# A change to a kernel

A Trainium2 kernel in Tile for eight cores. Each change is traced through the code before it is run; then its result is given, and at the end why.

## The inputs

From the reference program:

~~~python
kernel_name = 'mk_conv_seq_d2_conv_nchw256_17440b'
~~~

The reference program's inputs, by name, type and shape, before any split over the cores:

~~~text
x: bfloat16 [2, 256, 64, 64]
L0_conv_w_qkv: bfloat16 [768, 256]
L0_conv_w_proj: bfloat16 [256, 256]
L1_conv_g_w: bfloat16 [256, 256]
L1_conv_g_b: bfloat16 [256]
L1_conv_theta_w: bfloat16 [64, 64]
L1_conv_theta_b: bfloat16 [64]
L1_conv_phi_w: bfloat16 [64, 192]
L1_conv_phi_b: bfloat16 [64]
L1_conv_W_w: bfloat16 [256, 256]
L1_conv_W_b: bfloat16 [256]
L1_conv_bn_gamma: bfloat16 [256]
L1_conv_bn_beta: bfloat16 [256]
L1_conv_bn_mean: bfloat16 [256]
L1_conv_bn_var: bfloat16 [256]
~~~

## The kernel

This version passes the check below. Lines that stand in the diff are not repeated here, as marked.

~~~python
from concourse import bass, mybir
# ... lines 2 to 14 stand in the diff
    def __init__(self, tc, ins, outs):
        self.tc, self.nc, self.ins, self.out = tc, tc.nc, ins, outs[0]
    def open_pools(self, stack):
        tc = self.tc
        self.cp = stack.enter_context(tc.sbuf_pool(name="const", bufs=1))
        self.wp = stack.enter_context(tc.sbuf_pool(name="work", bufs=2))
        self.pp = stack.enter_context(tc.sbuf_pool(name="pexp", bufs=5))
        self.sp = stack.enter_context(tc.psum_pool(name="spsum", bufs=2))
        self.ap = stack.enter_context(tc.psum_pool(name="acc", bufs=1))
# ... lines 24 to 29 stand in the diff
        pid = nc.sync.partition_id()
        self.xs = [[cp.tile([128, 2, 1024], BF, name=f"x{b}_{j}") for j in range(4)] for b in range(2)]
        xv = [x[b].rearrange("(hf p) h w -> p hf (h w)", hf=2) for b in range(2)]
        def ldx(b, j, lo, hi, eng):
            eng.dma_start(out=self.xs[b][j][:, :, lo:hi], in_=xv[b][:, :, 1024 * j + lo:1024 * j + hi])
        w3 = cp.tile([96, 256], BF, name="w3")
        self.w3 = w3
        wq = ins["L0_conv_w_qkv"].rearrange("(t h r) c -> t h r c", t=3, h=8)
        ldx(0, 0, 0, 512, nc.scalar)
        for t in range(3):
# ... lines 40 to 46 stand in the diff
        nc.sync.dma_start(out=self.vt[12:13, 0:64], in_=ins["L1_conv_phi_b"].rearrange("(a p) -> a p", a=1))
        nc.sync.dma_start(out=self.vt[12:13, 64:128], in_=ins["L1_conv_theta_b"].rearrange("(a p) -> a p", a=1))
        def nat(nm):
            t = cp.tile([128, 2, 256], BF, name="n_" + nm)
            nc.sync.dma_start(out=t[:], in_=ins[nm].rearrange("(a p) c -> p a c", a=2))
            return t
        self.wp_n, self.g_n, self.W_n = nat("L0_conv_w_proj"), nat("L1_conv_g_w"), nat("L1_conv_W_w")
        self.pt_n = cp.tile([128, 256], BF, name="pt_n")
        nc.gpsimd.memset(self.pt_n[:], 0.0)
        nc.sync.dma_start(out=self.pt_n[0:64, 64:256], in_=ins["L1_conv_phi_w"][:, :])
        nc.sync.dma_start(out=self.pt_n[64:128, 0:64], in_=ins["L1_conv_theta_w"][:, :])
        for j in range(4):
            ldx(1, j, 0, 1024, nc.sync)
        self.xo = [cp.tile([128, 2, 4, 128], BF, name=f"xo{b}") for b in range(2)]
        for b in range(2):
            for hf in range(2):
                src = x[b].rearrange("(hf p) h w -> p hf (h w)", hf=2)[:, hf].rearrange("p (e r t) -> p e r t", e=4, r=8)
                nc.sync.dma_start(out=self.xo[b][:, hf, :, :], in_=src[:, :, bass.ds(pid, 1), :].rearrange("p e r t -> p e (r t)"))
    def tiles(self):
        cp, nc = self.cp, self.nc
        self.ident = cp.tile([128, 128], BF, name="ident")
        make_identity(nc, self.ident[:])
# ... lines 69 to 105 stand in the diff
        vT = T([128, 13], "vT", F32)
        self.vT = vT
        ps = self.scr([128, 16], BF)
        nc.tensor.transpose(ps[:, 0:13], self.vt[:, :], self.ident[0:13, 0:13])
        nc.vector.tensor_copy(out=vT[:], in_=ps[:, 0:13])
# ... lines 111 to 139 stand in the diff
                    nc.tensor.transpose(ps[:, ch, 128 * oh:128 * oh + 128], src[:, oh, 128 * ch:128 * ch + 128], self.ident[:])
            nc.vector.tensor_copy(out=dst[:], in_=ps[:])
            yield
        self.ptT = T([128, 2, 128], "ptT")
        ps = self.scr([128, 2, 128], BF)
        for ch in range(2):
            nc.tensor.transpose(ps[:, ch, :], self.pt_n[:, 128 * ch:128 * ch + 128], self.ident[:])
        nc.vector.tensor_copy(out=self.ptT[:], in_=ps[:])
        yield
        ps = self.scr([128, 2])
        for oh in range(2):
            for ch in range(2):
# ... lines 152 to 256 stand in the diff
        nc.vector.tensor_scalar(out=nm[:], in0=m[:], scalar1=-1.0, scalar2=None, op0=ALU.mult)
        ps = self.scr([128, 512])
# ... lines 259 to 375 stand in the diff
        for v in gen:
            yield v
def kernel(tc, ins, outs):
    from contextlib import ExitStack
    k = Kernel(tc, ins, outs)
# ... lines 381 to 392 stand in the diff
~~~

## The check

Each version is built for the chip and then run in the instruction-level simulator with its race detector on. The run must end, and the outputs must be finite and agree with the reference within bounds. A version can fail by a data race, a semaphore race, a deadlock, NaN or inf, wrong values, a read of memory that it has not written, or a refusal by the build. The simulator fills memory that was never written with NaN and refuses most reads of bytes that still belong to an earlier tile. Tile gives a tile its slot at its first write; tiles of one tag take their slots in the order in which the code first writes them, while other ready work may be reordered; a deadlock over slots is found when the kernel is built.

## Change 1, to the kernel above

~~~diff
--- before.py
+++ after.py
@@ -2,13 +2,16 @@
 from concourse.masks import make_identity
 BF = mybir.dt.bfloat16
 F32 = mybir.dt.float32
+I32 = mybir.dt.int32
+U16 = mybir.dt.uint16
 ACTF = mybir.ActivationFunctionType
 ALU = mybir.AluOpType
 AX = mybir.AxisListType
 ENG = mybir.EngineType
 GROUPS = [list(range(8))]
 SCALE = 32.0 ** -0.5
-PAYW = 324
+SAFE = 40.0
+SUPERS = [(0, 1, 2), (3, 4, 5), (6, 7)]
 def input_shard_spec():
     return {}
 class Kernel:
@@ -24,6 +27,10 @@
         self.rp = stack.enter_context(tc.psum_pool(name="scr", bufs=1))
     def scr(self, shape, dt=F32):
         return self.rp.tile(shape, dt, tag="scr", name="scr")
+    def stile(self):
+        return self.sp.tile([128, 3, 512], F32, tag="s", name="s")
+    def ptile(self):
+        return self.pp.tile([128, 3, 512], BF, tag="p", name="p")
     def loads(self):
         nc, cp, ins = self.nc, self.cp, self.ins
         x = ins["x"]
@@ -40,7 +47,7 @@
             nc.sync.dma_start(out=w3[32 * t:32 * t + 32, :], in_=wq[t, bass.ds(pid, 1), :, :].rearrange("h r c -> (h r) c"))
         ldx(0, 0, 512, 1024, nc.scalar)
         for j in range(1, 4):
-            ldx(0, j, 0, 1024, nc.sync if j % 2 else nc.scalar)
+            ldx(0, j, 0, 1024, nc.sync)
         self.vt = cp.tile([13, 128], BF, name="vt")
         for i, nm in enumerate(["g_b", "W_b", "bn_gamma", "bn_beta", "bn_mean", "bn_var"]):
             nc.sync.dma_start(out=self.vt[2 * i:2 * i + 2, :], in_=ins["L1_conv_" + nm].rearrange("(a p) -> a p", a=2))
@@ -69,37 +76,46 @@
         T = lambda shape, name, dt=BF: cp.tile(shape, dt, name=name)
         self.wq4 = T([128, 2, 128], "wq4")
         self.wk4 = T([128, 2, 128], "wk4")
+        self.wqk = T([128, 2, 64], "wqk")
         self.wv = T([128, 2, 32], "wv")
-        self.Q = [[T([128, 512], f"q{b}_{j}") for j in range(8)] for b in range(2)]
-        self.K = [[T([128, 512], f"k{b}_{j}") for j in range(8)] for b in range(2)]
-        self.V = [[T([128, 4, 64], f"v{b}_{j}") for j in range(8)] for b in range(2)]
+        self.Q = [T([128, 4096], f"q{b}") for b in range(2)]
+        self.K = [T([128, 4096], f"k{b}") for b in range(2)]
+        self.V = [T([128, 32, 33], f"v{b}") for b in range(2)]
         for b in range(2):
-            for j in range(8):
-                nc.gpsimd.memset(self.V[b][j][:, :, 32:64], 1.0)
+            nc.gpsimd.memset(self.V[b][:, :, 32:33], 1.0)
         R4 = lambda f: [[f(b, e) for e in range(4)] for b in range(2)]
-        self.att_s = {}
-        self.att_r = R4(lambda b, e: T([32, 8, 128], f"ar{b}{e}"))
-        self.pay = R4(lambda b, e: T([32, PAYW], f"pay{b}{e}"))
-        self.kvk = R4(lambda b, e: [T([128, PAYW], f"kv{b}{e}{k}") for k in range(2)])
+        self.att_s = R4(lambda b, e: T([128, 8, 32], f"as{b}{e}"))
+        self.att_r = R4(lambda b, e: T([128, 8, 32], f"ar{b}{e}"))
+        self.kvr = R4(lambda b, e: T([128, 3, 8, 32], f"kv{b}{e}"))
+        self.kp = [T([128, 3, 32], f"kp{i}") for i in range(2)]
+        self.ones = T([128, 128], "ones")
+        nc.gpsimd.memset(self.ones[:], 1.0)
+        for i in range(2):
+            nc.gpsimd.memset(self.kp[i][64:128, 2, :], 1.0)
+        self.gwa = [[T([128, 2, 257], f"gw{b}{e}") for e in range(4)] for b in range(2)]
         for b in range(2):
             for e in range(4):
-                nc.gpsimd.memset(self.pay[b][e][:], 1.0)
+                nc.gpsimd.memset(self.gwa[b][e][:, :, 256:257], 1.0)
         self.x1 = R4(lambda b, e: T([128, 2, 128], f"x1{b}{e}"))
         self.th = [T([65, 512], f"th{b}") for b in range(2)]
-        self.phiA = [T([65, 1024], f"ph{b}") for b in range(2)]
-        self.osb = [T([128, 4, 2, 128], f"osb{b}") for b in range(2)]
-        self.fin = [T([128, 8, 1024], f"fin{b}") for b in range(2)]
+        self.osb = R4(lambda b, e: T([128, 2, 128], f"osb{b}{e}"))
+        self.fin = R4(lambda b, e: T([128, 8, 256], f"fin{b}{e}"))
         self.mx = [T([128, 4, 4], f"mx{b}", F32) for b in range(2)]
+        self.nrm = T([128, 4, 4], "nrm", F32)
+        self.attx = T([128, 32, 32], "attx")
+        nc.gpsimd.memset(self.attx[:], 0.0)
+        self.mask = T([128, 128], "mask", U16)
     def prep_qkv(self):
         nc = self.nc
+        ps = self.scr([128, 2, 96], BF)
         for hf in range(2):
-            ps = self.scr([128, 96], BF)
-            nc.tensor.transpose(ps[:, :], self.w3[:, 128 * hf:128 * hf + 128], self.ident[0:96, 0:96])
-            for w4, o in ((self.wq4, 0), (self.wk4, 32)):
-                nc.vector.tensor_copy(
-                    out=w4[:, hf, :].rearrange("p (r d) -> p r d", r=4),
-                    in_=ps[:, o:o + 32].unsqueeze(1).to_broadcast([128, 4, 32]))
-            nc.vector.tensor_copy(out=self.wv[:, hf, :], in_=ps[:, 64:96])
+            nc.tensor.transpose(ps[:, hf, :], self.w3[:, 128 * hf:128 * hf + 128], self.ident[0:96, 0:96])
+        for w4, o in ((self.wq4, 0), (self.wk4, 32)):
+            nc.vector.tensor_copy(
+                out=w4[:].rearrange("p c (r d) -> p c r d", r=4),
+                in_=ps[:, :, o:o + 32].unsqueeze(2).to_broadcast([128, 2, 4, 32]))
+        nc.vector.tensor_copy(out=self.wv[:], in_=ps[:, :, 64:96])
+        nc.vector.tensor_copy(out=self.wqk[:], in_=ps[:, :, 0:64])
     def prep_rest(self):
         nc, cp = self.nc, self.cp
         T = lambda shape, name, dt=BF: cp.tile(shape, dt, name=name)
@@ -111,29 +127,21 @@
         gb = T([128, 2], "gb16")
         nc.vector.tensor_copy(out=gb[:], in_=ps[:, 0:2])
         s = T([128, 2], "s_bn", F32)
+        half = T([128, 2], "half", F32)
+        nc.gpsimd.memset(half[:], -0.5)
         nc.vector.tensor_scalar(out=s[:], in0=vT[:, 10:12], scalar1=1e-5, scalar2=None, op0=ALU.add)
-        nc.scalar.activation(out=s[:], in_=s[:], func=ACTF.Sqrt)
-        nc.vector.reciprocal(s[:], s[:])
+        nc.gpsimd.tensor_tensor(out=s[:], in0=s[:], in1=half[:], op=ALU.pow)
+        yield
         nc.vector.tensor_tensor(out=s[:], in0=s[:], in1=vT[:, 4:6], op=ALU.mult)
         tb = T([128, 2], "tb", F32)
         self.tb = tb
         nc.vector.tensor_tensor(out=tb[:], in0=vT[:, 2:4], in1=vT[:, 8:10], op=ALU.subtract)
         nc.vector.tensor_tensor(out=tb[:], in0=tb[:], in1=s[:], op=ALU.mult)
         nc.vector.tensor_tensor(out=tb[:], in0=tb[:], in1=vT[:, 6:8], op=ALU.add)
-        yield
-        self.wpT = T([32, 8, 256], "wpT")
-        for hg in range(2):
-            ps = self.scr([32, 4, 256], BF)
-            for h in range(4):
-                for oh in range(2):
-                    c = (4 * hg + h) * 32
-                    nc.tensor.transpose(ps[:, h, 128 * oh:128 * oh + 128], self.wp_n[:, oh, c:c + 32], self.ident[:])
-            nc.vector.tensor_copy(out=self.wpT[:, 4 * hg:4 * hg + 4, :], in_=ps[:])
-            yield
         for oh in range(2):
             nc.vector.tensor_scalar(out=self.W_n[:, oh, :], in0=self.W_n[:, oh, :], scalar1=s[:, oh:oh + 1], scalar2=None, op0=ALU.mult)
-        self.gT, self.WsT = T([128, 2, 256], "gT"), T([128, 2, 256], "WsT")
-        for dst, src in ((self.gT, self.g_n), (self.WsT, self.W_n)):
+        self.wpT, self.gT, self.WsT = T([128, 2, 256], "wpT"), T([128, 2, 256], "gT"), T([128, 2, 256], "WsT")
+        for dst, src in ((self.wpT, self.wp_n), (self.gT, self.g_n), (self.WsT, self.W_n)):
             ps = self.scr([128, 2, 256], BF)
             for ch in range(2):
                 for oh in range(2):
@@ -152,105 +160,204 @@
                 nc.tensor.matmul(ps[:, oh:oh + 1], self.WsT[:, ch, 128 * oh:128 * oh + 128], gb[:, ch:ch + 1], start=ch == 0, stop=ch == 1)
         nc.vector.tensor_tensor(out=tb[:], in0=tb[:], in1=ps[:, 0:2], op=ALU.add)
         yield
+        self.gwT, self.pwT = T([128, 2, 256], "gwT"), T([128, 2, 128], "pwT")
+        for dst, w, n in ((self.gwT, self.gT, 256), (self.pwT, self.ptT, 128)):
+            ps = self.scr([128, 2, n])
+            for ch in range(2):
+                for kh in range(2):
+                    nc.tensor.matmul(ps[:, ch, :], self.wp_n[:, kh, 128 * ch:128 * ch + 128], w[:, kh, :], start=kh == 0, stop=kh == 1)
+            nc.vector.tensor_copy(out=dst[:], in_=ps[:])
+            yield
     def xslice(self, b, j, ch, lo, n):
         return self.xs[b][j // 2][:, ch, 512 * (j % 2) + lo:512 * (j % 2) + lo + n]
-    def do_q(self, b, j, w=None, dst=None):
-        nc = self.nc
-        w, dst = (w or self.wq4), (dst or self.Q)
+    def proj(self, ps, b, j, w):
+        for ch in range(2):
+            self.nc.tensor.matmul(ps, w[:, ch, :], self.xslice(b, j, ch, 0, 512), start=ch == 0, stop=ch == 1)
+    def do_direct(self, kind, b, j):
+        w, dst = (self.wq4, self.Q) if kind == "q" else (self.wk4, self.K)
         ps = self.scr([128, 512])
-        for ch in range(2):
-            nc.tensor.matmul(ps[:], w[:, ch, :], self.xslice(b, j, ch, 0, 512), start=ch == 0, stop=ch == 1)
-        nc.vector.tensor_copy(out=dst[b][j][:], in_=ps[:])
-    def do_k(self, b, j):
-        self.do_q(b, j, self.wk4, self.K)
+        self.proj(ps[:], b, j, w)
+        self.nc.vector.tensor_copy(out=dst[b][:, 512 * j:512 * j + 512], in_=ps[:])
+    def do_qk(self, b, j):
+        nc = self.nc
+        ps = self.scr([64, 512])
+        self.proj(ps[:], b, j, self.wqk)
+        st = self.wp.tile([64, 512], BF, name="stage")
+        nc.vector.tensor_copy(out=st[:], in_=ps[:])
+        for r in range(4):
+            for i, dst in enumerate((self.Q, self.K)):
+                nc.sync.dma_start(out=dst[b][32 * r:32 * r + 32, 512 * j:512 * j + 512], in_=st[32 * i:32 * i + 32, :])
     def do_v(self, b, j):
         nc = self.nc
         ps = self.scr([128, 4, 32])
         for kt in range(4):
             for ch in range(2):
                 nc.tensor.matmul(ps[:, kt, :], self.xslice(b, j, ch, 128 * kt, 128), self.wv[:, ch, :], start=ch == 0, stop=ch == 1)
-        nc.vector.tensor_copy(out=self.V[b][j][:, :, 0:32], in_=ps[:])
-    def evac(self, b, c, acc):
+        nc.vector.tensor_copy(out=self.V[b][:, 4 * j:4 * j + 4, 0:32], in_=ps[:])
+    def norms(self, b):
         nc, wp = self.nc, self.wp
-        t1 = wp.tile([64, 512], F32, name="ev1", bufs=1)
-        nc.vector.tensor_copy(out=t1[:], in_=acc[64:128, :])
-        t2 = wp.tile([64, 512], F32, name="ev2", bufs=1)
-        nc.vector.tensor_tensor(out=t2[:], in0=acc[0:64, :], in1=t1[:], op=ALU.add)
-        tr = wp.tile([32, 16, 32], F32, name="ev3", bufs=1)
-        nc.vector.transpose(tr[:].rearrange("p a b -> p (a b)"), t2[32:64, :])
-        rc = wp.tile([32, 16], F32, name="ev4")
-        nc.vector.reciprocal(rc[:], tr[:, :, 0])
-        bc = wp.tile([32, 16, 32], F32, name="ev5", bufs=1)
-        nc.vector.tensor_copy(out=bc[:], in_=rc[:].unsqueeze(2).to_broadcast([32, 16, 32]))
-        rb = wp.tile([32, 512], F32, name="ev6", bufs=1)
-        nc.vector.transpose(rb[:], bc[:].rearrange("p a b -> p (a b)"))
-        if c % 2 == 0:
-            self.att_s[b, c // 2] = wp.tile([32, 8, 128], BF, name="att_s")
-        dst = self.att_s[b, c // 2][:].rearrange("p s f -> p (s f)")[:, 512 * (c % 2):512 * (c % 2) + 512]
-        nc.vector.tensor_tensor(out=dst, in0=t2[0:32, :], in1=rb[:], op=ALU.mult)
+        for i, t in enumerate((self.Q, self.K)):
+            for q in range(4):
+                sq = wp.tile([32, 1024], BF, name="sq")
+                nc.gpsimd.tensor_tensor(out=sq[:], in0=t[b][0:32, 1024 * q:1024 * q + 1024], in1=t[b][0:32, 1024 * q:1024 * q + 1024], op=ALU.mult)
+                yield
+                ps = self.scr([128, 8])
+                for k in range(8):
+                    nc.tensor.matmul(ps[:, k:k + 1], sq[:, 128 * k:128 * k + 128], self.ones[0:32, 0:1], start=True, stop=True)
+                nc.vector.tensor_reduce(out=self.nrm[:, 2 * b + i, q:q + 1], in_=ps[:], axis=AX.X, op=ALU.max)
+                yield
+    def flag(self):
+        nc, wp = self.nc, self.wp
+        n16 = wp.tile([128, 4], F32, name="n16", bufs=1)
+        nc.vector.tensor_reduce(out=n16[:], in_=self.nrm[:], axis=AX.X, op=ALU.max)
+        nb = wp.tile([128, 4], BF, name="nb", bufs=1)
+        nc.vector.tensor_scalar(out=nb[:], in0=n16[:], scalar1=1.01, scalar2=None, op0=ALU.mult)
+        ps = self.scr([1, 4, 128], BF)
+        for i in range(4):
+            nc.tensor.transpose(ps[:, i, :], nb[:, i:i + 1], self.ident[:])
+        m = wp.tile([1, 4], F32, name="fm", bufs=1)
+        nc.vector.tensor_reduce(out=m[:], in_=ps[:], axis=AX.X, op=ALU.max)
+        yield
+        pr = wp.tile([1, 2], F32, name="fp", bufs=1)
+        mv = m[:].rearrange("p (b i) -> p b i", b=2)
+        nc.vector.tensor_tensor(out=pr[:], in0=mv[:, :, 0], in1=mv[:, :, 1], op=ALU.mult)
+        ok = wp.tile([1, 2], F32, name="fo", bufs=1)
+        nc.vector.tensor_scalar(out=ok[:], in0=pr[:], scalar1=(SAFE / SCALE) ** 2, scalar2=None, op0=ALU.is_le)
+        bad = wp.tile([1, 1], F32, name="fb", bufs=1)
+        nc.vector.tensor_tensor(out=bad[:], in0=ok[:, 0:1], in1=ok[:, 1:2], op=ALU.mult)
+        nc.vector.tensor_scalar(out=bad[:], in0=bad[:], scalar1=-1.0, scalar2=1.0, op0=ALU.mult, op1=ALU.add)
+        fi = wp.tile([1, 1], I32, name="fi", bufs=1)
+        nc.vector.tensor_copy(out=fi[:], in_=bad[:])
+        b16 = wp.tile([1, 1], BF, name="fb16", bufs=1)
+        nc.vector.tensor_copy(out=b16[:], in_=bad[:])
+        ps = self.scr([128, 1])
+        nc.tensor.matmul(ps[:], self.ones[0:1, :], b16[:], start=True, stop=True)
+        nc.vector.tensor_copy(out=self.mask[:], in_=ps[:].to_broadcast([128, 128]))
+        self.fi = fi
+        yield
+    def fallback(self):
+        nc, tc, wp = self.nc, self.tc, self.wp
+        fv = nc.values_load(self.fi[0:1, 0:1], engines=mybir.ALL_ENGINES, min_val=0, max_val=1)
+        with tc.If(fv > 0):
+            for b in range(2):
+                with tc.For_i(0, 32) as i:
+                    s, p = self.stile(), self.ptile()
+                    q = self.Q[b][0:32, bass.ds(i * 128, 128)]
+                    mx = wp.tile([128, 8], F32, name="fmx", bufs=1)
+                    for k in range(8):
+                        nc.tensor.matmul(s[:, 0, :], q, self.K[b][0:32, 512 * k:512 * k + 512], start=True, stop=True)
+                        nc.vector.tensor_reduce(out=mx[:, k:k + 1], in_=s[:, 0, :], axis=AX.X, op=ALU.max)
+                    nm = wp.tile([128, 1], F32, name="fnm", bufs=1)
+                    nc.vector.tensor_reduce(out=nm[:], in_=mx[:], axis=AX.X, op=ALU.max)
+                    nc.vector.tensor_scalar(out=nm[:], in0=nm[:], scalar1=-SCALE, scalar2=None, op0=ALU.mult)
+                    for k in range(8):
+                        nc.tensor.matmul(s[:, 0, :], q, self.K[b][0:32, 512 * k:512 * k + 512], start=True, stop=True)
+                        nc.scalar.activation(out=p[:, 0, :], in_=s[:, 0, :], func=ACTF.Exp, scale=SCALE, bias=nm[:])
+                        tp = self.scr([128, 4, 128], BF)
+                        for a in range(4):
+                            nc.tensor.transpose(tp[:, a, :], p[:, 0, 128 * a:128 * a + 128], self.ident[:])
+                        pt = p[:, 1, :].rearrange("p (a q) -> p a q", a=4)
+                        nc.vector.tensor_copy(out=pt, in_=tp[:])
+                        for a in range(4):
+                            nc.tensor.matmul(s[:, 1, 0:33], pt[:, a, :], self.V[b][:, 4 * k + a, :], start=k + a == 0, stop=k == 7 and a == 3)
+                    r = wp.tile([128, 1], F32, name="fr", bufs=1)
+                    nc.vector.reciprocal(r[:], s[:, 1, 32:33])
+                    nc.vector.tensor_scalar(out=self.attx[:, bass.ds(i, 1), :].rearrange("p a d -> p (a d)"), in0=s[:, 1, 0:32], scalar1=r[:], scalar2=None, op0=ALU.mult)
+                if b == 0:
+                    for e in range(4):
+                        nc.vector.tensor_copy(out=self.att_s[0][e][:], in_=self.attx[:, 8 * e:8 * e + 8, :])
+    def evac(self, b, cs, acc):
+        nc, wp = self.nc, self.wp
+        n = len(cs)
+        rc = wp.tile([128, 3, 4], F32, name="rc")
+        nc.vector.reciprocal(rc[:, 0:n, :], acc[:, 0:n, :, 32])
+        for i, c in enumerate(cs):
+            dst = self.att_s[b][c // 2][:, 4 * (c % 2):4 * (c % 2) + 4, :]
+            nc.vector.tensor_tensor(out=dst, in0=acc[:, i, :, 0:32], in1=rc[:, i, :].unsqueeze(2).to_broadcast([128, 4, 32]), op=ALU.mult)
+        if b == 1:
+            for i, c in enumerate(cs):
+                dst = self.att_s[b][c // 2][:, 4 * (c % 2):4 * (c % 2) + 4, :]
+                nc.vector.copy_predicated(dst, self.mask[:].rearrange("p (a d) -> p a d", a=4), self.attx[:, 4 * c:4 * c + 4, :])
+            for c in cs:
+                if c % 2:
+                    self.a2a(b, c // 2)
     def a2a(self, b, e):
         cc = self.cc
         sem = self.sem_a[b][e]
-        inc = cc.remote_dma_broadcast_einops(self.att_r[b][e][:], self.att_s[b, e][:], remote_sem=sem, rearrange="R p S f -> S p R f")
+        inc = cc.remote_dma_broadcast_einops(self.att_r[b][e][:], self.att_s[b][e][:], remote_sem=sem, rearrange="R p S f -> S p R f")
         cc.wait_inc(sem, inc, acquire=[self.att_r[b][e][:]])
     def post(self, b, e):
         nc, wp = self.nc, self.wp
-        ps = self.scr([128, 2, 128])
+        fast = b == 1 and e == 3
+        ps = self.scr([128, 2, 128], BF)
+        av = self.att_r[b][e][:].rearrange("p h d -> p (h d)")
+        for ch in range(2):
+            nc.tensor.transpose(ps[:, ch, :], av[:, 128 * ch:128 * ch + 128], self.ident[:])
+        aT = wp.tile([128, 2, 128], BF, name="aT")
+        nc.vector.tensor_copy(out=aT[:], in_=ps[:])
+        if not fast:
+            yield
+        x1 = self.x1[b][e]
+        xo = self.xo[b][:, :, e, :]
+        def residual():
+            ps = self.scr([128, 2, 128])
+            for oh in range(2):
+                for ch in range(2):
+                    nc.tensor.matmul(ps[:, oh, :], self.wpT[:, ch, 128 * oh:128 * oh + 128], aT[:, ch, :], start=ch == 0, stop=ch == 1)
+            nc.vector.tensor_tensor(out=x1[:], in0=ps[:], in1=xo, op=ALU.add)
+        if fast:
+            ps = self.ap.tile([128, 3, 128], F32, tag="acc", name="cv")
+            ops = [(self.gT, self.ptT, xo), (self.gwT, self.pwT, aT[:])]
+        else:
+            residual()
+            yield
+            ps = self.scr([128, 3, 128])
+            ops = [(self.gT, self.ptT, x1[:])]
+        n = len(ops)
+        for oh in range(3):
+            for k, (g, pt, src) in enumerate(ops):
+                for ch in range(2):
+                    w = g[:, ch, 128 * oh:128 * oh + 128] if oh < 2 else pt[:, ch, :]
+                    nc.tensor.matmul(ps[:, oh, :], w, src[:, ch, :], start=k + ch == 0, stop=k == n - 1 and ch == 1)
+        kp = self.kp[e % 2]
         for oh in range(2):
-            for h in range(8):
-                nc.tensor.matmul(ps[:, oh, :], self.wpT[:, h, 128 * oh:128 * oh + 128], self.att_r[b][e][:, h, :], start=h == 0, stop=h == 7)
-        x1 = self.x1[b][e]
-        nc.vector.tensor_tensor(out=x1[:], in0=ps[:], in1=self.xo[b][:, :, e, :], op=ALU.add)
-        yield
-        ps = self.scr([128, 3, 128])
-        for oh in range(2):
-            for ch in range(2):
-                nc.tensor.matmul(ps[:, oh, :], self.gT[:, ch, 128 * oh:128 * oh + 128], x1[:, ch, :], start=ch == 0, stop=ch == 1)
-        for ch in range(2):
-            nc.tensor.matmul(ps[:, 2, :], self.ptT[:, ch, :], x1[:, ch, :], start=ch == 0, stop=ch == 1)
-        gp = wp.tile([128, 2, 32], BF, name="gp")
-        for oh in range(2):
-            nc.vector.tensor_reduce(out=gp[:, oh, :], in_=ps[:, oh, :].rearrange("p (r w t) -> p w r t", r=2, t=2), axis=AX.XY, op=ALU.max)
+            nc.vector.tensor_reduce(out=kp[:, oh, :], in_=ps[:, oh, :].rearrange("p (r w t) -> p w r t", r=2, t=2), axis=AX.XY, op=ALU.max)
         phf = wp.tile([64, 32], F32, name="phf")
         nc.vector.tensor_reduce(out=phf[:], in_=ps[0:64, 2, :].rearrange("p (r w t) -> p w r t", r=2, t=2), axis=AX.XY, op=ALU.max)
-        ph = wp.tile([64, 32], BF, name="phb")
-        nc.vector.tensor_scalar(out=ph[:], in0=phf[:], scalar1=self.vT[0:64, 12:13], scalar2=None, op0=ALU.add)
+        nc.vector.tensor_scalar(out=kp[0:64, 2, :], in0=phf[:], scalar1=self.vT[0:64, 12:13], scalar2=None, op0=ALU.add)
+        cc, sem = self.cc, self.sem_k[b][e]
+        inc = cc.remote_dma_broadcast_einops(self.kvr[b][e][:], kp[:], remote_sem=sem, repeat="R p a f -> S p a R f")
+        cc.wait_inc(sem, inc, acquire=[self.kvr[b][e][:]])
         nc.vector.tensor_scalar(out=self.th[b][0:64, 128 * e:128 * e + 128], in0=ps[64:128, 2, :], scalar1=self.vT[64:128, 12:13], scalar2=None, op0=ALU.add)
-        yield
-        ps = self.scr([32, 256])
-        for ch in range(2):
-            nc.tensor.matmul(ps[:], gp[:, ch, :], self.WsT[:, ch, :], start=ch == 0, stop=ch == 1)
-        pay = self.pay[b][e]
-        nc.vector.tensor_copy(out=pay[:, 0:256], in_=ps[:])
-        pst = self.scr([32, 64], BF)
-        nc.tensor.transpose(pst[:], ph[:], self.ident[0:64, 0:64])
-        nc.vector.tensor_copy(out=pay[:, 258:322], in_=pst[:])
-        cc, sem = self.cc, self.sem_k[b][e]
-        inc = 0
+        if fast:
+            residual()
+        yield
+    def phi(self, b, kt, rows):
+        return self.kvr[b][kt // 2][0:rows, 2].rearrange("p r k -> p (r k)")[:, 128 * (kt % 2):128 * (kt % 2) + 128]
+    def gw(self, b, e, tail=False):
+        nc = self.nc
+        ps = self.scr([128, 2, 256])
         for k in range(2):
-            inc += cc.remote_dma_broadcast_einops(self.kvk[b][e][k][:], pay[16 * k:16 * k + 16, :], remote_sem=sem, repeat="R p f -> S (R p) f")
-        cc.wait_inc(sem, inc, acquire=[t[:] for t in self.kvk[b][e]])
-        yield
-    def keys(self, b, e):
-        nc = self.nc
-        ps = self.scr([65, 2, 128], BF)
-        for k in range(2):
-            nc.tensor.transpose(ps[:, k, :], self.kvk[b][e][k][:, 258:323], self.ident[:])
-        nc.vector.tensor_copy(out=self.phiA[b][:, 256 * e:256 * e + 256], in_=ps[:].rearrange("p a b -> p (a b)"))
-        yield
-    def l1max(self, b, e, qp):
-        nc = self.nc
-        ps = self.scr([128, 2, 256])
-        for i in range(2):
-            q = 2 * qp + i
-            nc.tensor.matmul(ps[:, i, :], self.th[b][0:64, 128 * q:128 * q + 128], self.phiA[b][0:64, 256 * e:256 * e + 256], start=True, stop=True)
-        nc.vector.tensor_reduce(out=self.mx[b][:, 2 * qp:2 * qp + 2, e], in_=ps[:], axis=AX.X, op=ALU.max)
-    def l1(self, b):
+            for ch in range(2):
+                nc.tensor.matmul(ps[:, k, :], self.kvr[b][e][:, ch].rearrange("p r k -> p (r k)")[:, 128 * k:128 * k + 128], self.WsT[:, ch, :], start=ch == 0, stop=ch == 1)
+        cp = nc.scalar.copy if tail else nc.vector.tensor_copy
+        cp(out=self.gwa[b][e][:, :, 0:256], in_=ps[:])
+    def l1max(self, b, e, qs, ps):
+        nc = self.nc
+        for i, q in enumerate(qs):
+            nc.tensor.matmul(ps[:, i, :], self.th[b][0:64, 128 * q:128 * q + 128], self.kvr[b][e][0:64, 2].rearrange("p r k -> p (r k)"), start=True, stop=True)
+        nc.vector.tensor_reduce(out=self.mx[b][:, qs[0]:qs[0] + len(qs), e], in_=ps[:, 0:len(qs), :], axis=AX.X, op=ALU.max)
+    def maxes(self, b, e):
+        self.gw(b, e)
+        yield
+        todo = [(k, (e,)) for k in range(e)] + [(e, (0, 1)), (e, (2, 3))]
+        todo = [(k, tuple(q for q in qs if q <= e)) for k, qs in todo]
+        for k, qs in todo:
+            if qs:
+                self.l1max(b, k, qs, self.scr([128, 2, 256]))
+                yield
+    def negmax(self, b):
         nc, wp = self.nc, self.wp
-        for e in range(4):
-            for qp in range(2):
-                self.l1max(b, e, qp)
-                yield
         m = wp.tile([128, 4], F32, name="m1")
         nc.vector.tensor_reduce(out=m[:], in_=self.mx[b][:], axis=AX.X, op=ALU.max)
         nm = wp.tile([128, 4], BF, name="nm1")
@@ -259,117 +366,234 @@
         for q in range(4):
             nc.tensor.matmul(ps[64:65, 128 * q:128 * q + 128], nm[:, q:q + 1], self.ident[:], start=True, stop=True)
         nc.vector.tensor_copy(out=self.th[b][64:65, :], in_=ps[64:65, :])
+    def send_out(self, b, q):
+        cc, sem, nc = self.cc, self.sem_o[b][q], self.nc
+        fin = self.fin[b][q]
+        inc = cc.remote_dma_broadcast_einops(fin[:], self.osb[b][q][:].rearrange("p h t -> p (h t)"), remote_sem=sem, repeat="R p f -> S p R f")
+        cc.wait_inc(sem, inc, acquire=[fin[:]])
+    def store(self, b, q):
+        nc = self.nc
+        o = self.xs[b][q]
+        fv = self.fin[b][q][:].rearrange("p r (h t) -> p r h t", h=2)
+        ov = self.out[b].rearrange("(oh p) h w -> p oh (h w)", oh=2)
+        for oh in range(2):
+            nc.vector.tensor_copy(out=o[:, oh, :].rearrange("p (r t) -> p r t", r=8), in_=fv[:, :, oh, :])
+            nc.sync.dma_start(out=ov[:, oh, 1024 * q:1024 * q + 1024], in_=o[:, oh, :])
+    def l1_s(self, b, s, kts):
+        for i, kt in enumerate(kts):
+            self.nc.tensor.matmul(s[:, i, :], self.phi(b, kt, 65), self.th[b][:, :], start=True, stop=True)
+    def yav(self, b, y, pt, q, kts):
+        for kt in kts:
+            self.nc.tensor.matmul(y, pt[kt][:, 128 * q:128 * q + 128], self.gwa[b][kt // 2][:, kt % 2, :], start=kt == 0, stop=kt == 7)
+    def ynorm(self, y, act):
+        nc, wp = self.nc, self.wp
+        r = wp.tile([128, 1], F32, name="r1")
+        nc.vector.reciprocal(r[:], y[:, 256:257])
+        yn = wp.tile([128, 256], BF, name="yn")
+        if act:
+            nc.scalar.activation(out=yn[:], in_=y[:, 0:256], func=ACTF.Copy, scale=r[:])
+        else:
+            nc.vector.tensor_scalar(out=yn[:], in0=y[:, 0:256], scalar1=r[:], scalar2=None, op0=ALU.mult)
+        return yn
+    def yout(self, b, q, yn, yt):
+        nc = self.nc
+        for oh in range(2):
+            nc.tensor.transpose(yt[:, oh, :], yn[:, 128 * oh:128 * oh + 128], self.ident[:])
+        for oh in range(2):
+            nc.vector.scalar_tensor_tensor(out=self.osb[b][q][:, oh, :], in0=yt[:, oh, :], scalar=self.tb[:, oh:oh + 1], in1=self.x1[b][q][:, oh, :], op0=ALU.add, op1=ALU.add)
+        self.send_out(b, q)
+    def l1(self, b):
+        nc = self.nc
+        self.negmax(b)
         yield
         pt = []
         for lo, n in ((0, 3), (3, 3), (6, 2)):
-            s = self.sp.tile([128, 3, 512], F32, tag="s", name="s")
-            p = self.pp.tile([128, 3, 512], BF, tag="p", name="p")
-            for i in range(n):
-                nc.tensor.matmul(s[:, i, :], self.phiA[b][:, 128 * (lo + i):128 * (lo + i) + 128], self.th[b][:, :], start=True, stop=True)
+            s, p = self.stile(), self.ptile()
+            self.l1_s(b, s, range(lo, lo + n))
             nc.scalar.activation(out=p[:, 0:n, :], in_=s[:, 0:n, :], func=ACTF.Exp)
             pt += [p[:, i, :] for i in range(n)]
             yield
         for q in range(4):
             y = self.scr([128, 257])
-            for kt in range(8):
-                nc.tensor.matmul(y[:], pt[kt][:, 128 * q:128 * q + 128], self.kvk[b][kt // 2][kt % 2][:, 0:257], start=kt == 0, stop=kt == 7)
-            r = wp.tile([128, 1], F32, name="r1")
-            nc.vector.reciprocal(r[:], y[:, 256:257])
-            yn = wp.tile([128, 256], BF, name="yn")
-            nc.vector.tensor_scalar(out=yn[:], in0=y[:, 0:256], scalar1=r[:], scalar2=None, op0=ALU.mult)
-            yield
-            yt = self.scr([128, 2, 128], BF)
-            for oh in range(2):
-                nc.tensor.transpose(yt[:, oh, :], yn[:, 128 * oh:128 * oh + 128], self.ident[:])
-            for oh in range(2):
-                nc.vector.scalar_tensor_tensor(out=self.osb[b][:, q, oh, :], in0=yt[:, oh, :], scalar=self.tb[:, oh:oh + 1], in1=self.x1[b][q][:, oh, :], op0=ALU.add, op1=ALU.add)
-            yield
-        cc, sem = self.cc, self.sem_o[b]
-        src = self.osb[b][:].rearrange("p e h t -> p (e h t)")
-        inc = cc.remote_dma_broadcast_einops(self.fin[b][:], src, remote_sem=sem, repeat="R p f -> S p R f")
-        cc.wait_inc(sem, inc, acquire=[self.fin[b][:]])
-        yield
-        fv = self.fin[b][:].rearrange("p r (e h t) -> p r e h t", e=4, h=2)
-        ov = self.out[b].rearrange("(oh p) h w -> p oh (h w)", oh=2)
-        for oh in range(2):
-            for e in range(4):
-                nc.sync.dma_start(out=ov[:, oh, 1024 * e:1024 * e + 1024].rearrange("p (r t) -> p r t", r=8), in_=fv[:, :, e, oh, :])
-        yield
+            self.yav(b, y[:], pt, q, range(4))
+            yield
+            self.yav(b, y[:], pt, q, range(4, 8))
+            yn = self.ynorm(y, False)
+            yield
+            self.yout(b, q, yn, self.scr([128, 2, 128], BF))
+            yield
+        for q in range(4):
+            self.store(b, q)
+            yield
+    def l1_tail(self, b):
+        nc = self.nc
+        self.negmax(b)
+        sa, sb = self.stile(), self.stile()
+        pa, pb, pc = self.ptile(), self.ptile(), self.ptile()
+        self.l1_s(b, sa, range(0, 3))
+        nc.scalar.activation(out=pa[:], in_=sa[:], func=ACTF.Exp)
+        self.l1_s(b, sb, range(3, 6))
+        nc.scalar.activation(out=pb[:], in_=sb[:], func=ACTF.Exp)
+        sc = [self.ap.tile([128, 1, 512], F32, tag="acc", name="sc"), self.scr([128, 1, 512])]
+        for i in range(2):
+            self.l1_s(b, sc[i], [6 + i])
+            nc.scalar.activation(out=pc[:, i, :], in_=sc[i][:, 0, :], func=ACTF.Exp)
+        pt = [pa[:, i, :] for i in range(3)] + [pb[:, i, :] for i in range(3)] + [pc[:, i, :] for i in range(2)]
+        ya, yb = self.stile(), self.stile()
+        y = [ya[:, i, 0:257] for i in range(3)] + [yb[:, 0, 0:257]]
+        for q in range(3):
+            self.yav(b, y[q], pt, q, range(0, 3))
+        for q in range(3):
+            self.yav(b, y[q], pt, q, range(3, 6))
+        self.yav(b, y[3], pt, 3, range(0, 6))
+        for q in range(4):
+            self.yav(b, y[q], pt, q, range(6, 8))
+            yn = self.ynorm(y[q], True)
+            yt = self.scr([128, 2, 128], BF) if q % 2 else self.ap.tile([128, 2, 128], BF, tag="acc", name="yt")
+            self.yout(b, q, yn, yt)
+        for q in range(4):
+            self.store(b, q)
+    def order(self):
+        items = []
+        for b in range(2):
+            for cs in SUPERS:
+                for j in range(8):
+                    if b == 0 and cs[0] == 0 and j == 0:
+                        items += [(b, cs, c, kt) for c in cs for kt in range(4)]
+                    else:
+                        items += [(b, cs, c, 4 * j + kt) for kt in range(4) for c in cs]
+        return items
     def run(self):
         nc, tc = self.nc, self.tc
         self.prep_qkv()
-        items = [(b, c, t) for b in range(2) for c in range(8) for t in range(32)]
+        items = self.order()
         groups = [items[i:i + 3] for i in range(0, len(items), 3)]
         done = set()
         def need(kind, b, j):
-            if (kind, b, j) not in done:
+            if (kind, b, j) in done:
+                return False
+            if kind == "v":
+                self.do_v(b, j)
                 done.add((kind, b, j))
-                {"q": self.do_q, "k": self.do_k, "v": self.do_v}[kind](b, j)
-        def bg_qkv(b, q0):
+            elif b == 0 and j < 3:
+                self.do_direct(kind, b, j)
+                done.add((kind, b, j))
+            else:
+                self.do_qk(b, j)
+                done.update({("q", b, j), ("k", b, j)})
+            return True
+        s = self.stile()
+        for i, w in enumerate((self.wq4, self.wk4)):
+            self.proj(s[:, i, :], 0, 0, w)
+        nc.vector.tensor_copy(out=self.Q[0][:, 0:512], in_=s[:, 0, :])
+        nc.scalar.copy(out=self.K[0][:, 0:512], in_=s[:, 1, :])
+        done.update({("q", 0, 0), ("k", 0, 0)})
+        def first():
+            for kind, j in [("q", 1), ("q", 2), ("v", 0), ("k", 1), ("v", 1), ("k", 2), ("v", 2)]:
+                if need(kind, 0, j):
+                    yield
+            for j in range(3, 8):
+                for kind in "kv":
+                    if need(kind, 0, j):
+                        yield
+        def second():
+            yield from self.prep_rest()
             for j in range(8):
                 for kind in "kv":
-                    if (kind, b, j) not in done:
-                        need(kind, b, j)
+                    if need(kind, 1, j):
                         yield
-            for j in range(q0, 8):
-                if ("q", b, j) not in done:
-                    need("q", b, j)
-                    yield
-        def chain():
-            yield from self.at(0, bg_qkv(0, 1))
-            yield from self.at(6, self.prep_rest())
-            yield from self.at(30, bg_qkv(1, 0))
+            yield from self.norms(0)
+            yield from self.norms(1)
+            yield from self.flag()
+        def third():
+            yield from self.at(90, iter(()))
             for e in range(4):
-                yield from self.at(96 + 4 * e, self.post(0, e))
+                yield from self.post(0, e)
+                yield
             for e in range(4):
-                yield from self.at(122 + e, self.keys(0, e))
-            yield from self.at(128, self.l1(0))
-        def chain1():
-            for e in range(4):
-                yield from self.at((8 + 2 * e + 2) * 32 // 3 + 8, self.post(1, e))
-            for e in range(4):
-                yield from self.at(0, self.keys(1, e))
-            yield from self.at(0, self.l1(1))
+                yield from self.maxes(0, e)
+            yield from self.l1(0)
+        def fourth(e):
+            yield from self.post(1, e)
+            yield
+            yield from self.maxes(1, e)
         self.g = 0
-        bg, bg1 = chain(), chain1()
+        A, B = first(), second()
+        C = third()
+        D = [fourth(e) for e in range(3)]
+        ready = {}
         pq = []
         accs = {}
         def av(p, its):
-            for i, (b, c, t) in enumerate(its):
+            for i, (b, cs, c, t) in enumerate(its):
                 need("v", b, t // 4)
-                if t == 0:
-                    accs[b, c] = self.ap.tile([128, 512], F32, tag="acc", name="acc")
-                h = 64 * (t % 2)
-                acc = accs[b, c]
-                nc.tensor.matmul(acc[h:h + 64, :], self.V[b][t // 4][:, t % 4, :], p[:, i, :], start=t < 2, stop=t >= 30, tile_position=(0, h))
-                if t == 31:
-                    self.evac(b, c, acc)
-                    if c % 2:
-                        self.a2a(b, c // 2)
+                new = (b, cs) not in accs
+                if new:
+                    accs[b, cs] = [self.ap.tile([128, 3, 4, 33], F32, tag="acc", name="acc"), 0]
+                acc, cnt = accs[b, cs]
+                accs[b, cs][1] = cnt + 1
+                last = cnt + 1 == 32 * len(cs)
+                for k in range(4):
+                    nc.tensor.matmul(
+                        acc[:, cs.index(c), k, :], p[:, i, 128 * k:128 * k + 128], self.V[b][:, t, :],
+                        start=new and k == 0, stop=last and k == 3, skip_group_check=True)
+                if last:
+                    self.evac(b, cs, acc)
+                    for c2 in cs:
+                        if c2 % 2:
+                            ready[b, c2 // 2] = self.g
+                    if b == 0 and cs == SUPERS[-1]:
+                        for _ in B:
+                            pass
+                        self.fallback()
+                        for e in range(4):
+                            self.a2a(0, e)
         for g, its in enumerate(groups):
             self.g = g
-            s = self.sp.tile([128, 3, 512], F32, tag="s", name="s")
-            for i, (b, c, t) in enumerate(its):
+            for (b, cs, c, t) in its:
                 need("q", b, c)
                 need("k", b, t // 4)
+            s = self.stile()
+            for i, (b, cs, c, t) in enumerate(its):
                 r = 32 * ((3 * g + i) % 4)
-                nc.tensor.matmul(s[:, i, :], self.K[b][t // 4][r:r + 32, 128 * (t % 4):128 * (t % 4) + 128], self.Q[b][c][r:r + 32, :], start=True, stop=True, tile_position=(r, 0))
-            p = self.pp.tile([128, 3, 512], BF, tag="p", name="p")
+                nc.tensor.matmul(s[:, i, :], self.K[b][r:r + 32, 128 * t:128 * t + 128], self.Q[b][r:r + 32, 512 * c:512 * c + 512], start=True, stop=True, tile_position=(r, 0))
+            p = self.ptile()
             n = len(its)
             nc.scalar.activation(out=p[:, 0:n, :], in_=s[:, 0:n, :], func=ACTF.Exp, scale=SCALE)
             pq.append((p, its))
             if len(pq) > 2:
                 av(*pq.pop(0))
-            if g > 4 or g % 2:
-                if next(bg, "end") == "end":
-                    next(bg1, None)
+            if g < 6 or g % 2 == 0:
+                order = (A, B)
+            else:
+                order = (B, A)
+            for gen in order:
+                if next(gen, "end") != "end":
+                    break
+            else:
+                if next(C, "end") == "end":
+                    for e in range(3):
+                        if (1, e) in ready and g >= ready[1, e] + 3 and next(D[e], "end") != "end":
+                            break
         while pq:
             av(*pq.pop(0))
         self.g = 10 ** 6
-        for _ in bg:
+        for gen in [C] + D:
+            for _ in gen:
+                pass
+        for _ in self.post(1, 3):
             pass
-        for _ in bg1:
-            pass
+        b, e = 1, 3
+        t = self.stile()
+        tv = t[:].rearrange("p a (h k) -> p a h k", h=2)
+        for k in range(3):
+            self.l1max(b, k, (3,), tv[:, k])
+        t = self.stile()
+        tv = t[:].rearrange("p a (h k) -> p a h k", h=2)
+        self.l1max(b, e, (0, 1), tv[:, 0])
+        self.l1max(b, e, (2, 3), tv[:, 1])
+        self.gw(b, e, True)
+        self.l1_tail(b)
     def at(self, g0, gen):
         while self.g < g0:
             yield "wait"
@@ -381,12 +605,12 @@
     with ExitStack() as stack:
         k.open_pools(stack)
         k.tiles()
-        recv = [t[:] for bt in k.att_r for t in bt] + [t[:] for bt in k.kvk for et in bt for t in et] + [t[:] for t in k.fin]
-        with tc.collective(replica_groups=GROUPS, shared_outs=recv, sems=18) as cc:
+        recv = [t[:] for bt in k.att_r for t in bt] + [t[:] for bt in k.kvr for t in bt] + [t[:] for bt in k.fin for t in bt]
+        with tc.collective(replica_groups=GROUPS, shared_outs=recv, sems=24) as cc:
             k.cc = cc
             k.sem_a = [[cc.sems[4 * b + e] for e in range(4)] for b in range(2)]
             k.sem_k = [[cc.sems[8 + 4 * b + e] for e in range(4)] for b in range(2)]
-            k.sem_o = [cc.sems[16 + b] for b in range(2)]
+            k.sem_o = [[cc.sems[16 + 4 * b + e] for e in range(4)] for b in range(2)]
             k.loads()
             with tc.manual_schedule(engines={ENG.PE, ENG.Activation, ENG.DVE}):
                 k.run()
~~~

### Trace

1. The diff in order.
   - Constants: `SAFE`, `SUPERS`, `I32`, `U16` come in and `PAYW` goes.
   - Helpers: `stile` (tag "s", 3 banks) and `ptile` (tag "p").
   - `loads`: x of batch 0 moves to the sync queue.
   - `tiles`: one tile per batch for Q, K and V (33 columns); new att_s, att_r, kvr, kp, gwa, mask, attx, nrm; osb and fin split per e.
   - `prep_*`: pow on GpSimd replaces Sqrt; wpT has 128 partitions; products gwT and pwT are added.
   - Projections: `do_qk` replicates rows by DMA.
   - New `norms`, `flag`, `fallback` (an If with loops).
   - `evac`, `a2a`, `post`, `l1` are rewritten; `gw`, `maxes`, `l1_tail`, `store` are new.
   - `run`: new order, new generators, acc shared by three chunks.
   - Semaphores: 18 becomes 24.

2. PSUM space. "s" takes 2 × 3 banks, "acc" 1, "scr" 1, which is 8. The acc tile is 3·4·33·4 = 1584 B, one bank. `scr([128, 2, 256])` is 2048 B, exactly one bank. `ya[:, i, 0:257]` is 1028 B inside bank i. All fit.

3. Do 12 interleaved groups in one acc bank destroy each other? The flag is `start=new and k == 0`, so one matmul per (b, cs) clears. The Trainium skill's PSUM page says first_mm clears bits over the whole bank and the quadrants written, and a later matmul without it overwrites where the bit is clear and then adds. M is 128, so all quadrants are cleared. The k=1 matmul of the first item finds clear bits and overwrites; so does the first item of chunk 1; later ones on the same columns add. `last` comes at 96 items (64 for the last super). The closed-group pattern holds.

4. Attention layout. Key block t on partitions gives p[keys, queries]; `p[:, i, 128*k:...]` as stationary and `V[b][:, t, :]` give [128 queries, 33]. Column 32 is the memset 1.0, so it is the denominator. `evac` writes block `4 * (c % 2) + k` of att_s[c//2], which is token 1024e + 128·block. The send `R p S f -> S p R f` gives each rank its block with heads in R. xo picks `r=pid` of 8 per e: the same tokens. `post` transposes (h d) halves against wpT[128, 2, 256], whose halves are the same 128-channel halves. Correct.

5. Combined weights. gwT[c, o] = Σk wp[k, c]·gT[k, o], with lhsT `wp_n[:, kh, 128ch..]` and rhs `gT[:, kh, :]`. The fast branch sums gT·xo + gwT·aT, which equals g(x1). pwT is formed the same way. `W_n` is scaled by s before its transpose, as before.

6. Does post(0,e) run before a2a(0,e)? Items 0..255 are batch 0; item 255 is in group 85, and av lags by two, so it runs at g=87, where B is drained, the fallback is built and four a2a calls follow. C starts after `at(90, ...)`. Ordered.

7. Does `l1` hold the single scr slot over a yield? `y = self.scr([128, 257])` is written, then there is a yield, then more accumulation. Another scr request in between would wait for y on the in-order PE. Candidates: `need` in the main loop, B, and D. B has done every ("k",1,j) and ("v",1,j), and `do_qk` marks q too, so need returns False; A and B are exhausted; D runs only once C ends. The batch-1 `evac` takes no scr. The suspicion closes. C makes 16 + 16 + 20 steps from g=90, ending near g=142 of 171.

8. p slots. `l1` holds three of five; the main loop holds p_{g-1} and p_{g-2} while exp g wants one. av(g-2) follows S_g on PE and does not need p_g; of the exps, S_g needs only ones written before exp g. No cycle, and the old `l1` held three in the same way.

9. Tail slots. sa and sb are freed by exp before ya and yb are written. sc uses acc and scr after cv and residual are read. yt alternates acc and scr, each read by `yout`. pa, pb, pc use three of five. No circular wait.

10. Coverage of mx. `maxes(e)` does (k<e, q=e) and (e, q≤e). For batch 1, e=3 the code does k=0,1,2 with q=3, then (3, 0..3). All 16 entries are written before `negmax`.

11. Unwritten bytes? kp rows 64..127 of plane 2 are memset to 1.0, so `phi(..., 65)` has its ones row after the broadcast. gwa column 256 is memset. attx is memset to 0, mask is written in `flag` ahead of any batch-1 evac, and nrm gets 4 × 4 columns from two calls of `norms`. For the last super, `rc[:, 0:n, :]` is used only in the written part. Nothing is read unwritten.

12. Reused sources. kp[e % 2] is rewritten two posts later while its broadcast may still read it; likewise xs[b][q] becomes output staging. Both are declared tiles, and Tile tracks the reader of each operand before a later write. xs[0] has had its last projection by then, and xs[1] too at the tail.

13. The fallback. The loop takes s and p slots when s has been evacuated and three p's are live at most. `s[:, 1, 0:33]` accumulates in its own bank while bank 0 is refilled, so `start` in bank 0 does not clear it. att_s[0] is copied before its a2a; batch 1 takes attx through `copy_predicated`. No collective stands inside the If, so cores may branch differently. How manual scheduling treats the If is not in the printed lines.

14. Legality. `pow` on GpSimd has SBUF fp32 operands only. No GpSimd or DMA operand is PSUM. Each DVE instruction has at most one PSUM input. Semaphore indices run 0–7, 8–15, 16–23 within 24, and `recv` lists all 24 tiles. SBUF: xs 32, Q/K 32, fin 32, p 15, kvr 12, gwa 8 KiB and about 50 KiB more come to some 180 KiB, well below 208.

15. Weighing. The riskiest new accesses are the shared acc bank, closed by `start=new and k == 0`, and y held across a yield, closed by B being exhausted. The If with dynamic loops under manual scheduling leaves the residual doubt. No fault was followed to a failure, so the forecast is a pass.

Verdict before the run: it passes the check (chance of passing: 71 in 100).

### Result

The version passed the check.

## Why change 1 passed

A near version read memory that it had not written, or went out of bounds:

~~~text
concourse.bass_interp.WorkerFailure: Worker process crashed during simulation: 1 (exit code 1), 2 (exit code 1), 3 (exit code 1), 4 (exit code 1), 5 (exit code 1), 6 (exit code 1), 7 (exit code 1), 8 (exit code 1)
Worker 1 raised RuntimeError: Attempt to read data for sbuf tensor kp0_153 (id: 41) accessed memory that's partially uninitialized
(The other workers' errors are in this exception's `raised`, and on stderr.)
~~~

From that version to this one:

~~~diff
--- before.py
+++ after.py
@@ -92,5 +92,5 @@
         nc.gpsimd.memset(self.ones[:], 1.0)
         for i in range(2):
-            nc.gpsimd.memset(self.kp[i][64:65, 2, :], 1.0)
+            nc.gpsimd.memset(self.kp[i][64:128, 2, :], 1.0)
         self.gwa = [[T([128, 2, 257], f"gw{b}{e}") for e in range(4)] for b in range(2)]
         for b in range(2):
~~~

The place that could most easily have broken is plane 2 of `kp`. `post` writes planes 0 and 1 on all 128 partitions, but plane 2 only through `out=kp[0:64, 2, :]`. The send then takes the whole tile: `remote_dma_broadcast_einops(self.kvr[b][e][:], kp[:], ...)`. Partitions 64 to 127 of plane 2 are therefore read by the broadcast although no instruction in `post` writes them.

The line that covers them is `nc.gpsimd.memset(self.kp[i][64:128, 2, :], 1.0)`, run for both `kp` tiles. The near version wrote only `kp[i][64:65, 2, :]`, the single ones row that `phi(b, kt, 65)` consumes. Partitions 65 to 127 of that plane, 63 rows of 32 bf16 values, stayed unwritten.

Its message names `kp0_153` as "partially uninitialized", which fits; the message does not name the reading instruction, but the broadcast is the only printed read of a whole `kp` tile. The deciding rule comes from the check and the message: such a broadcast's read of bytes never written is refused, even when, as here, no later line uses the copies. `gw` reads planes 0 and 1; `l1max` and `phi` stop at partition 64 or 65.

A core that sent the unwritten rows on a chip was not run.

The trace in hindsight. The forecast was right. Step 11 decided it: "kp rows 64..127 of plane 2 are memset to 1.0" names the extent of which the near version wrote only row 64, though it ties it only to the ones row and not to the whole-tile send. Step 1 is false in "x of batch 0 moves to the sync queue": both halves of chunk 0 stay on `nc.scalar`, and of chunks 1 to 3 only chunk 2 changes queue; nothing later rests on it. Step 13's "att_s[0] is copied before its a2a; batch 1 takes attx through `copy_predicated`" holds. Step 14's "about 50 KiB more" was an estimate, not a sum; its listed parts fit the code. Step 12 rested on Tile's tracking of the broadcast source, step 13 on the unprinted treatment of the If under manual scheduling. The pass settles that the If builds and runs here; whether the arm's body was ever entered is not shown.

To carry over. When a send or copy takes a whole tile, check that every partition of every plane is written, including rows that the receiver never uses; a memset of only the row needed leaves the rest unwritten.
